# A change to a kernel

A Trainium2 kernel in raw Bass. Each change is traced through the code before it is run; then its result is given, and at the end why.

## The inputs

From the reference program:

~~~python
kernel_name = 'mk_hybrid_d1_jaxref_r8_bd9ab5'
~~~

The reference program's inputs, by name, type and shape:

~~~text
L0_attn_a_x: float32 [4, 1024, 256]
L0_attn_a_lora_start_indices: int32 [4]
L0_attn_a_Wq: float32 [256, 256]
L0_attn_a_Aq: float32 [4, 16, 256]
L0_attn_a_Bq: float32 [4, 256, 16]
L0_attn_a_Wk: float32 [256, 256]
L0_attn_a_Ak: float32 [4, 16, 256]
L0_attn_a_Bk: float32 [4, 256, 16]
L0_attn_a_Wv: float32 [256, 256]
L0_attn_a_Av: float32 [4, 16, 256]
L0_attn_a_Bv: float32 [4, 256, 16]
L0_attn_a_Wo: float32 [256, 256]
L0_attn_a_Ao: float32 [4, 16, 256]
L0_attn_a_Bo: float32 [4, 256, 16]
L0_attn_b_w_in: float32 [256, 1288]
L0_attn_b_conv_w: float32 [768, 4]
L0_attn_b_conv_b: float32 [768]
L0_attn_b_dt_bias: float32 [8]
L0_attn_b_A_log: float32 [8]
L0_attn_b_D: float32 [8]
L0_attn_b_norm_w: float32 [512]
L0_attn_b_w_out: float32 [512, 256]
L0_ffn_Wr: float32 [256, 4]
L0_ffn_br: float32 [4]
L0_ffn_Wg: float32 [4, 256, 1024]
L0_ffn_Wu: float32 [4, 256, 1024]
L0_ffn_Wd: float32 [4, 1024, 256]
~~~

## The kernel

This version passes the check below. Parts that the changes do not touch are left out, as marked.

~~~python
from contextlib import ExitStack
import numpy as np
import concourse.bass as bass
from concourse import mybir
F32 = mybir.dt.float32
F32R = mybir.dt.float32r
BF16 = mybir.dt.bfloat16
I32 = mybir.dt.int32
U32 = mybir.dt.uint32
ALU = mybir.AluOpType
ACT = mybir.ActivationFunctionType
AX = mybir.AxisListType.X
P = 128
BATCH, SEQ, D = 4, 1024, 256
# ... lines 15 to 17 left out
HEADS, DH = 16, 16
GROUP = 4
GROUPS = HEADS // GROUP
ADAPTERS, RANK = 4, 16
EXPERTS, FF = 4, 1024
# ... lines 23 to 28 left out
class Semaphores:
    def __init__(self, nc, ctx):
        self.nc, self.ctx, self.held = nc, ctx, {}
    def __call__(self, name):
        if name not in self.held:
            self.held[name] = self.ctx.enter_context(self.nc.semaphore(name))
# ... lines 35 to 42 left out
class Steps:
    def __init__(self, eng, sem, base=0):
        self.eng, self.sem, self.base, self.n = eng, sem, base, 0
    def __call__(self, ins, wait=True):
        ins.then_inc(self.sem, 1)
        self.n += 1
        if wait:
            self.eng.wait_ge(self.sem, self.base + self.n)
def row_stats(nc, step, tiles, stats, mean_var, var_eps, done):
    for t, x in enumerate(tiles):
        step(nc.vector.bn_stats(stats[:, t], x), wait=t + 1 == len(tiles))
    step(nc.vector.memset(var_eps, 0.0), wait=False)
# ... lines 55 to 59 left out
def attention(nc, X, C, A):
    HALF = T // 2
    UNITS = BATCH * GROUPS
    BUFS = 5
    RING = 7
    BANKS = 4
# ... lines 66 to 71 left out
    NC = len(CHUNKS)
    TOTAL = 2 * UNITS * NC
# ... lines 74 to 81 left out
    def issued_after(N):
        return CUTS[N + 1]
# ... lines 84 to 87 left out
    def cut(at):
        whole = int(at)
        return min(TOTAL, 2 * NC * whole + sum(x <= at - whole for x in chunk_at) // 2 * 2)
    CUTS = [cut(1 + LEAD)] + [cut(1 + U + LEAD + core_at[n]) for U in range(UNITS) for n in range(CORE)]
    def max_piece_after(p):
        N = next(N for N in range(-1, UNITS * CORE) if issued_after(N) >= (p + 1) * NC)
        return N + 2
    MAX_AT = {}
    for p in range(2, 2 * UNITS):
        MAX_AT.setdefault(max_piece_after(p), []).append(p)
    LORA_AT, XT_AT, OUT_AT, QK_AT, V_AT, LORA_O_AT = (1, 4, 9), (6, 7, 12, 13), (15, 17, 19, 21), (3, 5, 7, 9), (3, 5, 7, 9), 13
    def pieces_after(U, n):
        b, s = U // GROUPS, U % GROUPS
        found = [("max", p) for p in MAX_AT.get(U * CORE + n, [])]
        if s == 0 and b + 1 < BATCH and n in LORA_AT:
            found.append(("lora", b + 1, LORA_AT.index(n)))
        if s == 0 and b + 1 < BATCH and n in XT_AT:
            found.append(("xt", b + 1, XT_AT.index(n)))
        if s == 0 and b >= 1 and n in OUT_AT:
            found.append(("out", b - 1, OUT_AT.index(n)))
        if s % 2 == 1 and b + 1 < BATCH and n in QK_AT:
            found.append(("qk", 2 * b + 2 + s // 2, QK_AT.index(n)))
        if s == 2 and b + 1 < BATCH and n in V_AT:
            found.append(("v", b + 1, V_AT.index(n)))
# ... lines 112 to 114 left out
    EARLY = ([("lora", 0, m) for m in range(2)] + [("xt", 0, i) for i in range(4)] + [("qk", 0, i) for i in range(4)] +
             [("lora", 0, m) for m in (2, 3)] + [("v", 0, i) for i in range(4)])
    AMID = {9: ("qk", 1, 0), 17: ("qk", 1, 1), 25: ("qk", 1, 2), 29: ("max", 0), 33: ("qk", 1, 3), 55: ("max", 1)}
    LATE = [("out", BATCH - 1, i) for i in range(4)]
    entries = list(EARLY)
    for k in range(CUTS[0]):
        entries.append(("chunk", k))
        if k in AMID:
            entries.append(AMID[k])
    for U in range(UNITS):
        for n in range(CORE):
            N = U * CORE + n
            entries += [("chunk", k) for k in range(issued_after(N - 1), issued_after(N))]
            entries += pieces_after(U, n)
    entries += LATE
    BANK = {e: i % BANKS for i, e in enumerate(entries)}
    BY_DVE = [e for e in entries if e[0] in ("lora", "out")]
    BY_ACT = [e for e in entries if e[0] in ("xt", "qk", "v", "max")]
    PIECES = [e for e in entries if e[0] != "chunk"]
    PIECE_NO = {e: i for i, e in enumerate(PIECES)}
    ACT_NO = {e: i for i, e in enumerate(BY_ACT)}
    DVE_NO = {e: i for i, e in enumerate(BY_DVE)}
    SELECTS = ([(0, m) for m in range(4)] + [(1, m) for m in range(3)] + [(2, m) for m in range(3)] + [(1, 3)] +
               [(3, m) for m in range(3)] + [(2, 3), (3, 3)])
    SELECT_NO = {e: i for i, e in enumerate(SELECTS)}
    BEFORE = {e: entries[i - BANKS] for i, e in enumerate(entries) if i >= BANKS}
    assert len(BANK) == len(entries)
    with ExitStack() as held, ExitStack() as ctx:
        sems = Semaphores(nc, held)
        def sb(name, shape, dt=F32):
            return ctx.enter_context(nc.sbuf_tensor("a_" + name, shape, dt))
        def sem(name):
            return sems("a_" + name)
        ps_e = ctx.enter_context(nc.psum_tensor("a_ps_e", [P, HEAD_BANKS, 512], F32))
        ps_m = ctx.enter_context(nc.psum_tensor("a_ps_m", [P, BANKS, 512], F32))
        ps_a = ctx.enter_context(nc.psum_tensor("a_ps_a", [P, 512], F32))
# ... lines 151 to 159 left out
        a_cat = sb("a_cat", [64, 4, D])
        low_and_less = sb("low_and_less", [P, 4, D])
        a_sel = low_and_less[0:64]
        w_t = sb("w_t", [P, 4, DT, D])
        b_t = sb("b_t", [64, 4, D])
        w_eff = sb("w_eff", [P, DT, 4, D])
# ... lines 166 to 172 left out
        xn = sb("xn", [P, HALF, D])
        x_t = sb("x_t", [P, DT, SEQ])
        raw = sb("raw", [P, 4, 512])
        swapped = sb("swapped", [P, 2, 512])
        high = sb("high", [P, 2, 512])
        low = sb("low", [P, 2, 512])
        q_st = sb("q_st", [P, BUFS, SEQ], F32R)
        k_st = sb("k_st", [P, BUFS, SEQ], F32R)
        vals = sb("vals", [P, 2, T, (HEADS + 1) * 17])
        peak = sb("peak", [P, 2, 2, T, 2])
        less = sb("less", [P, 2, 2 * T])
        less_t = low_and_less[64:64 + 2 * T, 0].rearrange("p (a q) -> p a q", a=2)
        stats = C["stats"]
        scr = [nc.dram_tensor(f"a_scr_{n}", (2, HEADS // 2, 4, DH, SEQ), F32, kind="Internal").ap() for n in "qk"]
        sums_d = nc.dram_tensor("a_sums", (2, 2, 2, GROUP, 512), F32, kind="Internal").ap()
        inverse_d = nc.dram_tensor("a_inverse", (2, 2, 2 * GROUP, 512), F32, kind="Internal").ap()
# ... lines 189 to 197 left out
        rotated, high_ready, low_ready = sem("rotated"), sem("high_ready"), sem("low_ready")
        scr_out = [sem(f"scr_out{i}") for i in range(2)]
        pair_in = [C["sems"](f"rows_pair{i}") for i in range(BUFS)]
        rows_in = [C["sems"](f"rows_top{i}") for i in range(BUFS)]
        score_ps, chunk_max, less_ready = sem("score_ps"), sem("chunk_max"), sem("less_ready")
        shifted_ps, exp_done, masked, pv_done, acc_sb = (
            sem(n) for n in ("shifted_ps", "exp_done", "masked", "pv_done", "acc_sb"))
        sums_out = [sem(f"sums_out{c}") for c in range(2)]
        out_in = [sem(f"out_in{c}") for c in range(2)]
        sums_in = [sem(f"sums_in{c}") for c in range(2)]
        inverse_out = [sem(f"inverse_out{c}") for c in range(2)]
        den_in = [sem(f"den_in{c}") for c in range(2)]
# ... lines 210 to 215 stand in the diff
            x = A["x"]
            for m, name in enumerate("qkvo"):
                sp.dma_start(w_nat[:, m], A["W" + name].rearrange("(t p) d -> p t d", p=P)).then_inc(w_in, 16)
            for half in range(2):
                sp.dma_start(X[:, half * HALF:(half + 1) * HALF], x[:, half * HALF:(half + 1) * HALF]
                             ).then_inc(x_in[0], 16)
            for m, name in enumerate("qkvo"):
                for t in range(2):
                    sp.dma_start(b_nat[:, m, t], A["B" + name][:, t * P:(t + 1) * P, :].rearrange("e p r -> p e r")
                                 ).then_inc(b_in, 16)
            sp.wait_ge(scr_ready, 2)
            for n in range(2):
                for par in range(2):
                    for half in range(2):
                        sp.dma_start(scr[n][par, :, 2, :, half * 512:(half + 1) * 512],
                                     high[:, n]).then_inc(scr_filled, 16)
            def swap(blk, i):
                sp.wait_ge(piece_act, ACT_NO["qk", blk, i] + 1)
                if blk >= 1 or i >= 2:
# ... lines 235 to 247 stand in the diff
                sp.dma_start(sums_d[(U // 2) % 2, c, U % 2], acc[16:P:32, c]).then_inc(sums_out[c], 16)
                if b >= 1 and g < 2:
                    sp.wait_ge(piece_ps, PIECE_NO["out", b - 1, 3] + 1)
                for u in range(GROUP):
                    at = 64 * (g % 2) + DH * u
# ... lines 253 to 265 left out
            def spread_inverse(B, c):
                sp.wait_ge(inverse_out[c], 16 * (B + 1))
                if B >= 1:
                    sp.wait_ge(normed, 2 * B - 1 + c)
                sp.dma_start(den[:, c], inverse_d[B % 2, c].unsqueeze(1).to_broadcast([2 * GROUP, DH, 512])
                             ).then_inc(den_in[c], 16)
# ... lines 272 to 284 stand in the diff
                for n in range(CORE):
                    if U >= 1 and n == 2:
                        collect(U - 1, 1)
                    if U >= 2 and U % 2 == 0 and n == 4:
                        gather_sums(U - 1, 1)
                    if U >= 2 and U % 2 == 0 and n == 8:
                        store_inverse(U // 2 - 1, 1)
                    if U >= 2 and U % 2 == 0 and n == 10:
                        spread_inverse(U // 2 - 1, 1)
# ... lines 294 to 302 stand in the diff
                        gather_sums(U, 0)
                    if n == 18 and U % 2 == 1:
                        store_inverse(U // 2, 0)
                    if n == 20 and U % 2 == 1:
                        spread_inverse(U // 2, 0)
            collect(UNITS - 1, 1)
            gather_sums(UNITS - 1, 1)
            store_inverse(UNITS // 2 - 1, 1)
            spread_inverse(UNITS // 2 - 1, 1)
            sp.wait_ge(normed, UNITS)
        @block.vector
        def _(dve):
# ... lines 315 to 334 left out
            def norm(b, t):
# ... lines 336 to 341 left out
                nc.vector.tensor_scalar(xn[:, t % HALF], X[:, b * T + t], mean_var[:, b * T + t, 0:1],
                                        rstd[:, b * T + t:b * T + t + 1], ALU.subtract, ALU.mult).then_inc(xn_ready, 1)
            def merge(b, m):
# ... lines 345 to 348 left out
                nc.vector.tensor_tensor(w_eff[:, :, m, :], w_t[:, m], ps_m[:, BANK[e]].rearrange("p (t o) -> p t o", t=DT),
                                        ALU.add).then_inc(piece_dve, 1)
            def add_out(b, i):
                e = "out", b, i
                dve.wait_ge(piece_ps, PIECE_NO[e] + 1)
                to = X[:, b * T + 2 * i:b * T + 2 * i + 2]
                nc.vector.tensor_tensor(to, to, ps_m[:, BANK[e]].rearrange("p (t d) -> p t d", t=2), ALU.add
                                        ).then_inc(piece_dve, 1)
            def maxima(k0, k1):
                for k in range(k0, k1):
                    p, (i, c, r) = k // NC, CHUNKS[k % NC]
                    bank, w = BANK["chunk", k], width(k)
                    dve.wait_ge(score_ps, k + 1)
                    if c == i // HALF:
                        nc.vector.tensor_tensor_reduce(ps_m[:, bank, 0:w], ps_m[:, bank, 0:w], causal[:, 512 - w:], 1.0,
                                                       MASKED, ALU.add, ALU.max, peak[:, p % 2, r, i, c:c + 1]
                                                       ).then_inc(chunk_max, 1)
                    else:
                        nc.vector.tensor_reduce(peak[:, p % 2, r, i, c:c + 1], ps_m[:, bank, 0:w], AX, ALU.max
                                                ).then_inc(chunk_max, 1)
                    if k % NC == NC - 1:
                        fold(p)
            def fold(p):
                at = peak[:, p % 2]
                dve.wait_ge(chunk_max, (p + 1) * NC)
# ... lines 374 to 376 left out
                nc.vector.tensor_scalar(less[:, p % 2].rearrange("p (r t) -> p r t", r=2), at[:, :, :, 0], -1.0, None,
# ... lines 378 to 381 left out
            def turn_first(i):
                half = slice(i // 2 * 512, i // 2 * 512 + 512)
                dve.wait_ge(swap_in[i], 32)
                nc.vector.tensor_tensor(raw[:, i], raw[:, i], rope[:, 0, half], ALU.mult).then_inc(dve_step, 1)
                step(nc.vector.tensor_tensor(swapped[:, i % 2], swapped[:, i % 2], rope[:, 1, half], ALU.mult),
# ... lines 387 to 389 left out
                nc.vector.tensor_tensor(raw[:, i], raw[:, i], swapped[:, i % 2], ALU.add).then_inc(rotated, 1)
# ... lines 391 to 408 left out
            for U in range(UNITS):
                b, g = U // GROUPS, U % GROUPS
                more = b + 1 < BATCH
                for n in range(CORE):
                    N = U * CORE + n
                    maxima(issued_after(N - 1), issued_after(N))
                    if g == 0 and more and n in LORA_AT:
                        merge(b + 1, LORA_AT.index(n))
                    if g == 2 and b >= 1 and n == LORA_O_AT:
                        merge(b, 3)
                    if g == 0 and b >= 1 and n in OUT_AT:
                        add_out(b - 1, OUT_AT.index(n))
                    if g == 0 and more and n in (2, 3, 8, 10):
                        t = 2 * (2, 3, 8, 10).index(n)
# ... lines 423 to 428 left out
            invert(UNITS // 2 - 1, 1)
# ... lines 430 to 433 left out
        def _(pool):
            nc.gpsimd.memset(high[:, 0], 0.0).then_inc(scr_ready, 1)
            nc.gpsimd.memset(high[:, 1], 1.0).then_inc(scr_ready, 1)
# ... lines 437 to 440 left out
            def select(b, m):
                if b >= 1:
                    pool.wait_ge(piece_ps, PIECE_NO["lora", b - 1, m] + 1)
                nc.gpsimd.tensor_tensor(a_sel[:, m], a_cat[:, m], picked[:, 3, b:b + 1].to_broadcast([64, D]), ALU.mult
                                        ).then_inc(selected, 1)
            def rotate(blk, i, part):
                half = slice(i // 2 * 512, i // 2 * 512 + 512)
                base = (4 * (blk - 1) + i) * 2
                if part == 0:
                    pool.wait_ge(swap_in[i], 32 * (blk + 1))
                    nc.gpsimd.tensor_tensor(raw[:, i], raw[:, i], rope[:, 0, half], ALU.mult).then_inc(pool_step, 1)
                elif part == 1:
                    nc.gpsimd.tensor_tensor(swapped[:, i % 2], swapped[:, i % 2], rope[:, 1, half], ALU.mult
                                            ).then_inc(pool_step, 1)
                else:
                    pool.wait_ge(pool_step, base + 2)
# ... lines 457 to 463 stand in the diff
                    pool.wait_ge(scr_out[k], 96 * (blk + 1))
                if p == 0:
                    pool.wait_ge(scr_filled, 16 * 8)
                if p >= BUFS:
                    pool.wait_ge(shifted_ps, ((p - BUFS) // 2 + 1) * 2 * CORE)
                for n, to in enumerate((q_st, k_st)):
                    pool.dma_start(to[:, p % BUFS, :],
                                   scr[n][blk % 2, 2 * (p % 4):2 * (p % 4) + 2].rearrange("h c d q -> (h c d) q")
                                   ).then_inc(pair_in[p % BUFS], 16)
            def put_rows(p):
                pool.wait_ge(piece_act, ACT_NO["max", p] + 1)
                pool.wait_ge(chunk_max, (p + 1) * NC)
                for r in range(2):
                    pool.dma_start(q_st[64 * r + 32:64 * r + 33, p % BUFS, :],
                                   less_t[r * T:(r + 1) * T, p % 2, :]).then_inc(rows_in[p % BUFS], 16)
# ... lines 479 to 504 left out
            for i in range(4):
                for part in range(3):
                    rotate(1, i, part)
# ... lines 508 to 513 left out
            ROPE_AT = {6: (0, 0), 7: (0, 1), 8: (0, 2), 9: (1, 0), 10: (1, 1), 11: (1, 2), 12: (2, 0), 13: (2, 1),
                       14: (2, 2), 15: (0, 3), 17: (1, 3), 19: (3, 0), 21: (3, 1), 23: (3, 2)}
            for U in range(UNITS):
                b, g = U // GROUPS, U % GROUPS
                more = b + 1 < BATCH
                for n in range(CORE):
                    if DIAG[n // 2]:
                        mask(U, n)
                    if g % 2 == 1 and more and n in ROPE_AT:
                        i, part = ROPE_AT[n]
                        if part < 3:
                            rotate(2 * b + 2 + g // 2, i, part)
                        else:
                            remainder(2 * b + 2 + g // 2, i)
                    if g % 2 == 0 and U >= 2 and (U - 1) // GROUPS + 1 < BATCH and n in (1, 4):
                        remainder((U - 1) // GROUPS * 2 + 2 + (U - 1) % GROUPS // 2, 2 + (1, 4).index(n))
                    if n == 0 and U >= 1 and U + 1 < UNITS:
                        load(2 * (U + 1) + 1)
                    if n == 14 and U + 2 < UNITS:
# ... lines 533 to 543 left out
            scale(UNITS // 2 - 1, 1)
        @block.scalar
        def _(act):
            def evacuate(e):
                act.wait_ge(piece_ps, PIECE_NO[e] + 1)
                what, k, i = e[0], e[1], e[-1]
                bank = ps_m[:, BANK[e]]
                if what == "xt":
                    if k >= 1 and i == 0:
                        act.wait_ge(piece_ps, max(PIECE_NO["qk", 2 * k - 1, 3], PIECE_NO["v", k - 1, 3]) + 1)
                    nc.scalar.copy(x_t[:, i % 2, i // 2 * 512:i // 2 * 512 + 512], bank).then_inc(piece_act, 1)
                elif what == "qk":
                    if k >= 1:
                        act.wait_ge(low_ready, 4 * (k - 1) + i + 1)
                    nc.scalar.copy(raw[:, i], bank).then_inc(piece_act, 1)
                elif what == "v":
                    if k >= 2 and i == 0:
                        act.wait_ge(pv_done, (k - 1) * GROUPS * NS)
                    if k == 0 and i == 0:
                        act.wait_ge(ones_ready, 1)
                    to = vals[:, k % 2, 2 * i:2 * i + 2].rearrange("p t (h c) -> p t h c", c=17)[:, :, 0:HEADS, 0:DH]
                    nc.scalar.copy(to, bank.rearrange("p (t h d) -> p t h d", t=2, h=HEADS)).then_inc(piece_act, 1)
                else:
                    if k >= 2:
                        act.wait_ge(rows_in[(k - 2) % BUFS], 32 * ((k - 2) // BUFS + 1))
                    nc.scalar.copy(less_t[:, k % 2], bank[0:2 * T, 0:P]).then_inc(piece_act, 1)
            def round_high(blk, i):
                act.wait_ge(rotated, 4 * blk + i + 1)
                if blk == 0 and i == 0:
# ... lines 573 to 579 stand in the diff
                    act.wait_ge(sums_out[c], 16 * U)
                    act.wait_ge(out_in[c], 64 * U)
                nc.scalar.copy(acc[:, c], ps_a[:]).then_inc(acc_sb, 1)
            def exponential(U, n):
                N = U * CORE + n
                if N >= RING:
# ... lines 586 to 591 left out
            act.dma_start(starts_i[:], A["starts"].rearrange("(a n) -> a n", a=1).to_broadcast([64, ADAPTERS])
                          ).then_inc(tables_in, 16)
            for m, name in enumerate("qkvo"):
                act.dma_start(a_cat[:, m], A["A" + name].rearrange("e r d -> (e r) d")).then_inc(tables_in, 16)
            for m in range(4):
                act.wait_ge(wt_ps, m + 1)
                nc.scalar.copy(w_t[:, m], ps_e[:, m % HEAD_BANKS, :].rearrange("p (t d) -> p t d", t=DT)).then_inc(wt_sb, 1)
            act.dma_start(rope[:], A["rope"]).then_inc(rope_in, 16)
            for m in range(4):
                act.wait_ge(wt_ps, 5 + m)
                nc.scalar.copy(b_t[:, m], ps_e[0:64, (4 + m) % HEAD_BANKS, 0:D]).then_inc(wt_sb, 1)
# ... lines 603 to 608 left out
            for k in range(CUTS[0]):
                if k in AMID:
                    evacuate(AMID[k])
                if k in (25, 33, 41, 49):
                    round_high(1, (25, 33, 41, 49).index(k))
            for U in range(UNITS):
                b, g = U // GROUPS, U % GROUPS
                more = b + 1 < BATCH
                for n in range(CORE):
# ... lines 618 to 625 left out
                    if g % 2 == 1 and more and n in (11, 14, 21):
                        round_high(2 * b + 2 + g // 2, (11, 14, 21).index(n))
                    if g % 2 == 0 and U >= 2 and (U - 1) // GROUPS + 1 < BATCH and n == 2:
                        round_high((U - 1) // GROUPS * 2 + 2 + (U - 1) % GROUPS // 2, 3)
            take_sums(UNITS - 1, 1)
        @block.tensor
        def _(pe):
            ident = C["ident"]
            pe.wait_ge(w_in, 16 * 4)
            for m in range(4):
                if m >= HEAD_BANKS:
                    pe.wait_ge(wt_sb, m - HEAD_BANKS + 1)
                for d in range(DT):
                    for o in range(2):
                        last = nc.tensor.transpose(ps_e[:, m % HEAD_BANKS, d * D + o * P:d * D + o * P + P],
# ... lines 641 to 649 left out
            def bank_of(e):
                if e in BEFORE:
                    old = BEFORE[e]
                    if old[0] == "chunk":
                        pe.wait_ge(chunk_max, old[1] + 1)
# ... lines 655 to 658 left out
                return ps_m[:, BANK[e]]
            def low_rank(b, m):
# ... lines 661 to 664 left out
                for d in range(DT):
                    last = nc.tensor.matmul(bank[:, d * D:(d + 1) * D], a_sel[:, m, d * P:(d + 1) * P], b_t[:, m],
                                            start=(d == 0), stop=(d == DT - 1), skip_group_check=True)
                last.then_inc(piece_ps, 1)
            def turn_x(b, i):
                bank = bank_of(("xt", b, i))
                d, half = i % 2, i // 2
                pe.wait_ge(xn_ready, b * T + half * HALF + HALF)
# ... lines 673 to 675 left out
            def project(blk, i):
                bank = bank_of(("qk", blk, i))
                b, k, m, half = blk // 2, blk % 2, i % 2, i // 2
                pe.wait_ge(piece_act, ACT_NO["xt", b, 2 * half + 1] + 1)
                pe.wait_ge(piece_dve, DVE_NO["lora", b, m] + 1)
                for d in range(DT):
                    last = nc.tensor.matmul(bank, w_eff[:, d, m, k * P:(k + 1) * P],
                                            x_t[:, d, half * 512:(half + 1) * 512], start=(d == 0), stop=(d == DT - 1))
                last.then_inc(piece_ps, 1)
            def values(b, i):
# ... lines 686 to 688 left out
                for t in range(2):
                    for d in range(DT):
                        last = nc.tensor.matmul(bank[:, t * D:(t + 1) * D], x_t[:, d, (2 * i + t) * P:(2 * i + t + 1) * P],
                                                w_eff[:, d, 2], start=(d == 0), stop=(d == DT - 1))
                last.then_inc(piece_ps, 1)
            def project_out(b, i):
# ... lines 695 to 697 left out
                for t in range(2):
                    for d in range(DT):
                        last = nc.tensor.matmul(bank[:, t * D:(t + 1) * D],
# ... lines 701 to 703 left out
            def turn_less(p):
                bank = bank_of(("max", p))
                pe.wait_ge(less_ready, p + 1)
                nc.tensor.transpose(bank[0:2 * T, 0:P], less[:, p % 2], ident).then_inc(piece_ps, 1)
# ... lines 708 to 720 left out
            def scores(k):
                p, (i, c, _) = k // NC, CHUNKS[k % NC]
                banks = [bank_of(("chunk", k + r)) for r in range(2)]
                if k % NC == 0:
                    pe.wait_ge(pair_in[p % BUFS], 32 * (p // BUFS + 1))
                w = width(k)
                for r in range(2):
                    nc.tensor.matmul(banks[r][:, 0:w], q_st[rows(r), p % BUFS, i * P:(i + 1) * P],
                                     k_st[rows(r), p % BUFS, 512 * c:512 * c + w], start=True, stop=True
                                     ).then_inc(score_ps, 1)
            def shifted(U, n):
# ... lines 732 to 734 left out
                if n < 2:
                    pe.wait_ge(rows_in[p % BUFS], 32 * (p // BUFS + 1))
                if N >= 1:
                    pe.wait_ge(exp_done, max(2 * N + 2 - HEAD_BANKS, 1))
                for r in range(2):
                    nc.tensor.matmul(ps_e[:, (2 * N + r) % HEAD_BANKS, q0:], k_st[rows(r), p % BUFS, j * P:(j + 1) * P],
                                     q_st[rows(r), p % BUFS, 512 * c + q0:512 * (c + 1)], start=True, stop=True
                                     ).then_inc(shifted_ps, 1)
            def weigh(U, m):
                c, j = STEPS[m]
                b, g = U // GROUPS, U % GROUPS
# ... lines 746 to 750 left out
                    pe.wait_ge(acc_sb, 2 * U + c)
                q0 = begin(m)
                for u in range(GROUP):
                    h = g * GROUP + u
                    last = nc.tensor.matmul(ps_a[32 * u:32 * u + 32, q0:], vals[:, b % 2, j, 17 * h:17 * h + 32],
# ... lines 756 to 761 stand in the diff
                scores(k)
                if k + 1 in AMID:
                    piece(AMID[k + 1])
            for U in range(UNITS):
                for n in range(CORE):
                    N = U * CORE + n
                    shifted(U, n)
                    for k in range(issued_after(N - 1), issued_after(N), 2):
                        scores(k)
                    for e in pieces_after(U, n):
# ... lines 772 to 777 stand in the diff
                piece(e)
        ctx.close()
        sems.clear("a_")
def routed_ffn(nc, X, C, F, name):
    FT = FF // P
    HALVES = 2
    PER = NT // HALVES
    XE = 4
    MARKS = 3
    with ExitStack() as held, ExitStack() as ctx:
        sems = Semaphores(nc, held)
        def sb(n, shape, dt=F32):
            return ctx.enter_context(nc.sbuf_tensor(name + n, shape, dt))
        def sem(n):
            return sems(name + n)
        ps_g = ctx.enter_context(nc.psum_tensor(name + "ps_g", [P, 2, 512], F32))
        ps_u = ctx.enter_context(nc.psum_tensor(name + "ps_u", [P, 2, 512], F32))
        ps_h = ctx.enter_context(nc.psum_tensor(name + "ps_h", [P, 2, 512], F32))
        ps_x = ctx.enter_context(nc.psum_tensor(name + "ps_x", [P, 512], F32))
        ps_y = ctx.enter_context(nc.psum_tensor(name + "ps_y", [P, 512], F32))
        w_gu = sb("w_gu", [P, EXPERTS, DT, 2, FF])
        w_hi = sb("w_hi", [P, EXPERTS, DT, 2 * FF], F32R)
        w_d = sb("w_d", [P, EXPERTS, FT, D])
        w_r = sb("w_r", [P, DT, 32])
        lanes = sb("lanes", [P, 1 + P])
        b_r = sb("b_r", [P, EXPERTS])
# ... lines 804 to 806 left out
        logits = sb("logits", [P, NT, EXPERTS])
        w_sums = sb("w_sums", [P, EXPERTS])
        shift = sb("shift", [P, NT, EXPERTS])
        best = sb("best", [P, NT])
        expd = sb("expd", [P, NT, EXPERTS])
        top_w = sb("top_w", [P, NT])
        hot = sb("hot", [P, NT, EXPERTS])
        taken = sb("taken", [P, NT])
        hot_b = sb("hot_b", [P, NT, EXPERTS], BF16)
# ... lines 816 to 818 left out
        upto = sb("upto", [P, NT, EXPERTS])
        place = sb("place", [P, NT, EXPERTS])
        over = sb("over", [P, EXPERTS, NT])
        tiles = sb("tiles", [P, EXPERTS])
        first = sb("first", [P, EXPERTS])
# ... lines 824 to 845 left out
        hid_t = flat[:, 0:FF]
        rows = flat[:, FF:FF + 2 * D].rearrange("p (a d) -> p a d", a=2)
        xe = flat[:, free:free + XE * D].rearrange("p (a d) -> p a d", a=XE)
        xe_n = flat[:, free + XE * D:free + (XE + 2) * D].rearrange("p (a d) -> p a d", a=2)
        gate, hid = (flat[:, free + (XE + 2) * D + FF * k:free + (XE + 2) * D + FF * (k + 1)] for k in range(2))
        xe_hi = sb("xe_hi", [P, D], F32R)
        xe_lo = sb("xe_lo", [P, D], F32R)
        warm = sb("warm", [P, 1])
        loaded, saved, cleared, wd_in = (sem(n) for n in ("loaded", "saved", "cleared", "wd_in"))
        w_in = [sem(f"w_in{e}") for e in range(EXPERTS)]
# ... lines 856 to 874 left out
        PIECES = [(e, d) for e in range(EXPERTS) for d in range(DT)]
# ... lines 876 to 878 left out
        block = ctx.enter_context(nc.Block())
        @block.sync
        def _(sp):
            sp.wait_ge(cleared, 1)
            sp.dma_start(w_r[:, :, 0:EXPERTS], F["Wr"].rearrange("(t p) e -> p t e", p=P)).then_inc(loaded, 16)
            sp.dma_start(b_r[:], F["br"].rearrange("(a e) -> a e", a=1).to_broadcast([P, EXPERTS])).then_inc(loaded, 16)
            sp.dma_start(lanes[:], F["lanes"]).then_inc(loaded, 16)
            for e in range(EXPERTS):
                for k, w in enumerate(("Wg", "Wu")):
# ... lines 888 to 892 left out
            for e in range(EXPERTS):
                sp.dma_start(w_d[:, e], F["Wd"][e].rearrange("(t p) d -> p t d", p=P)).then_inc(wd_in, 16)
# ... lines 895 to 901 left out
        def _(dve):
# ... lines 903 to 907 left out
            step(nc.vector.tensor_copy(before_b[:], C["before"]))
# ... lines 909 to 915 left out
            def lower(n):
                e, d = PIECES[n]
                dve.wait_ge(hi_ready, n + 1)
                nc.vector.tensor_tensor(columns(e)[:, d].bitcast(F32R), columns(e)[:, d], w_hi[:, e, d].bitcast(F32),
                                        ALU.subtract).then_inc(lo_ready, 1)
            for b in range(BATCH):
                moments(b)
            def all_experts(v):
                return v.unsqueeze(2).to_broadcast([P, NT, EXPERTS])
            dve.wait_ge(sums_ps, 1)
            nc.vector.tensor_copy(w_sums[:], ps_y[:, 0:EXPERTS]).then_inc(sums_taken, 1)
# ... lines 927 to 929 left out
            per_tile = [P, NT, EXPERTS]
# ... lines 931 to 933 left out
            step(nc.vector.tensor_tensor(shift[:], b_r[:].unsqueeze(1).to_broadcast(per_tile), shift[:], ALU.subtract))
            def scores(h):
                some = slice(h * PER, (h + 1) * PER)
                dve.wait_ge(turned_ps, h + 1)
                step(nc.vector.tensor_tensor(
                    logits[:, some].rearrange("p (u k) e -> p u k e", k=4),
                    (ps_x, ps_y)[h][:].rearrange("p (k u c) -> p u k c", k=4, u=4)[:, :, :, 0:EXPERTS],
                    rstd[:, some].rearrange("p (u k) -> p u k", k=4).unsqueeze(3).to_broadcast([P, 4, 4, EXPERTS]),
# ... lines 942 to 950 left out
            nc.vector.tensor_tensor(logits[:], logits[:], all_experts(best[:]), ALU.subtract).then_inc(shifted, 1)
# ... lines 952 to 960 left out
            for e in range(EXPERTS):
                step(nc.vector.tensor_tensor_scan(upto[:, :, e], ones[:], totals[:, :, e], 0.0, ALU.mult, ALU.add),
                     wait=e + 1 == EXPERTS)
# ... lines 964 to 1030 left out
            def center(j):
# ... lines 1032 to 1034 left out
                nc.vector.tensor_scalar(xe_n[:, j % 2], xe[:, j % XE], xe_mv[:, j % 2, 0:1], xe_rs[:, j % 2:j % 2 + 1],
                                        ALU.subtract, ALU.mult).then_inc(xe_normed, 1)
            def take(j):
                dve.wait_ge(xe_ps, j + 1)
                nc.vector.tensor_copy(xe_hi[:], ps_x[:, 0:D]).then_inc(xe_sb, 1)
# ... lines 1040 to 1124 left out
        def _(act):
            def raise_high(n):
                e, d = PIECES[n]
                act.wait_ge(w_in[e], 32)
                nc.scalar.copy(w_hi[:, e, d], columns(e)[:, d]).then_inc(hi_ready, 1)
            def turned(g):
# ... lines 1131 to 1133 left out
                nc.scalar.copy(xn_t[:, :, g % 4], (ps_g, ps_u)[g % 2][:]).then_inc(xt_sb, 1)
            def take_logits(h):
# ... lines 1136 to 1138 left out
                nc.scalar.copy(logits_t, ps_h[:, h]).then_inc(logits_sb, 1)
# ... lines 1140 to 1161 left out
            def hidden(j):
                act.wait_ge(ht_ps, j + 1)
                nc.scalar.copy(hid_t[:, 512:1024], ps_h[:, 1]).then_inc(ht_hi, 1)
# ... lines 1165 to 1168 left out
        def _(pe):
# ... lines 1170 to 1233 left out
            def up(j, e):
# ... lines 1235 to 1238 left out
                for k, ps, done in ((0, ps_g, gate_ps), (1, ps_u, up_ps)):
                    for c in range(FF // 512):
                        col = k * FF + c * 512
                        high = w_hi[:, bass.ds(e, 1), :, col:col + 512]
                        low = w_gu[:, bass.ds(e, 1), :, k, c * 512:(c + 1) * 512].bitcast(F32R)
# ... lines 1244 to 1252 left out
            def down(j, e):
                pe.wait_ge(ht_lo, j + 1)
                pe.wait_ge(ht_hi, j + 1)
                if j == 0:
                    pe.wait_ge(wd_in, 16 * EXPERTS)
# ... lines 1258 to 1287 left out
def mamba(nc, X, C, M):
# ... lines 1289 to 1294 left out
    with ExitStack() as ctx:
        def sb(n, shape, dt=F32):
            return ctx.enter_context(nc.sbuf_tensor("m_" + n, shape, dt))
        def sem(n):
            return C["sems"]("m_" + n)
        def ps(n, banks=1):
            return ctx.enter_context(nc.psum_tensor("m_ps_" + n, [P, banks, 512], F32))
# ... lines 1302 to 1401 left out
        def _(dve):
# ... lines 1403 to 1452 left out
            def sums(b):
# ... lines 1454 to 1461 left out
                nc.vector.tensor_tensor(acs[:, 1], two[:, 1], acs[:, 0], ALU.subtract).then_inc(sums_ready, 1)
# ... lines 1463 to 1539 left out
        def _(pool):
            pool.wait_ge(stats_ready, 1)
            inverse_root(nc, rstd[:], var_eps[:], C).then_inc(rstd_ready, 1)
            def keep(b, t):
                N = b * T + t
                pool.wait_ge(xn_ready, N + 1)
                nc.gpsimd.tensor_tensor(X[:, N], X[:, N], xn[:, t], ALU.add).then_inc(xn_added, 1)
# ... lines 1547 to 1586 left out
        def _(act):
            def turned_x(b, i):
# ... lines 1589 to 1592 left out
                nc.scalar.copy(xn_t[:, i % 2, i // 2 * 512:i // 2 * 512 + 512], ps_r[:, 1]).then_inc(xt_sb, 1)
# ... lines 1594 to 1631 left out
            def keys(b, t):
# ... lines 1633 to 1636 left out
                nc.scalar.copy(b_tok[:], ps_b[:, 0, P:2 * P]).then_inc(b_ready, 1)
# ... lines 1638 to 1643 left out
            def turned(N):
# ... lines 1645 to 1647 left out
                nc.scalar.copy(y_t[:], ps_r[:, 0]).then_inc(yt_sb, 1)
# ... lines 1649 to 1654 left out
            for b in range(BATCH):
# ... lines 1656 to 1675 left out
                for t in range(T):
# ... lines 1677 to 1682 left out
                    if b + 1 < BATCH and t in XT_AT:
                        turned_x(b + 1, XT_AT.index(t))
# ... lines 1685 to 1689 left out
        def _(pe):
            ident = C["ident"]
            def turn_x(b, i):
                d, half = i % 2, i // 2
                pe.wait_ge(xn_ready, b * T + (half + 1) * HALF)
                if i >= 1:
                    pe.wait_ge(xt_sb, 4 * b + i)
                for t in range(HALF):
                    one = nc.tensor.transpose(ps_r[:, 1, t * P:(t + 1) * P], xn[:, half * HALF + t, d * P:(d + 1) * P],
# ... lines 1699 to 1709 left out
            def channels(b, n):
                c = ORDER[n]
                for k, bank in enumerate((ps_y, ps_o)):
# ... lines 1713 to 1789 left out
            def output(N):
# ... lines 1791 to 1793 left out
                for k in range(ZT):
                    one = nc.tensor.matmul(ps_z[:, 0, 0:D], y_t[:, k * P:(k + 1) * P], w_out[:, k], start=(k == 0),
# ... lines 1796 to 1801 left out
            for b in range(BATCH):
# ... lines 1803 to 1818 left out
                for t in range(T):
# ... lines 1820 to 1833 left out
                    if b + 1 < BATCH and t in XT_AT:
                        turn_x(b + 1, XT_AT.index(t))
# ... lines 1836 to 1853 left out
    table[:, 5 * P + 1:5 * P + 1 + SLOTS] = np.arange(SLOTS)
    table[:, 5 * P + 1 + SLOTS:5 * P + 1 + SLOTS + NT] = P * np.arange(NT)
    table[:, CONSTS - 1] = -0.5
    lanes = np.concatenate([i[:, None], np.tile(i[None, :], (P, 1))], 1).astype(np.float32)
    return {"const_table": table, "const_rope": rope, "const_lanes": lanes}
# ... lines 1859 to 1867 stand in the diff
            "upto": table[:, 4 * P:5 * P],
            "minus_half": table[:, CONSTS - 1:CONSTS],
            "adapter": table[:, 5 * P:5 * P + 1],
            "slot_no": table[:, 5 * P + 1:5 * P + 1 + SLOTS],
            "tile_tokens": table[:, 5 * P + 1 + SLOTS:CONSTS - 1],
# ... lines 1873 to 1878 stand in the diff
            def _(sp):
                sp.dma_start(table[:], I["const_table"]).then_inc(begun, 16)
                sp.wait_ge(begun, 16)
        for phase in phases:
            phase(nc, X, C, I, out)
# ... lines 1884 to 1889 stand in the diff
    def phase(nc, X, C, I, out):
        F = {k: I["L0_ffn_" + k] for k in ("Wr", "br", "Wg", "Wu", "Wd")}
        F["lanes"] = I["const_lanes"]
        F["x_rows"] = nc.dram_tensor(which + "x_rows", (NT * P, D), F32, kind="Internal").ap()
        F["turn"] = ("g1_", "g2_").index(which)
        F["y_rows"] = (nc.dram_tensor(which + "y_rows", (NT * P, D), F32, kind="Internal").ap() if F["turn"] == 0
# ... lines 1896 to 1898 left out
def phase_mamba(nc, X, C, I, out):
    mamba(nc, X, C, {k: I["L0_attn_b_" + k]
                     for k in ("w_in", "conv_w", "conv_b", "dt_bias", "A_log", "D", "norm_w", "w_out")})
PHASES = [phase_attention, phase_ffn("g1_"), phase_mamba, phase_ffn("g2_")]
def kernel(**inputs):
# ... lines 1904 to 1907 left out
    I = {k: nc.dram_tensor(k, a.shape, mybir.dt.from_np(a.dtype), kind="ExternalInput").ap()
         for k, a in arrays.items()}
    out = nc.dram_tensor("out", (BATCH, SEQ, D), F32, kind="ExternalOutput").ap()
    program(nc, I, out, PHASES)
    return run_bass_kernel_spmd(nc, [arrays], core_ids=[0]).results[0]["out"]
~~~

## The check

Each version is built for the chip and then run in the instruction-level simulator with its race detector on. The run must end, and the outputs must be finite and agree with the reference within bounds. A version can fail by a data race, a semaphore race, a deadlock, NaN or inf, wrong values, a read of memory that it has not written, or a refusal by the build. The simulator fills memory that was never written with NaN and refuses most reads of bytes that still belong to an earlier tile. The race detector takes semaphore waits and drains, with what follows from them, as order. Queue order serves between TensorE's matmuls and transposes, except in the row-tile case below; on another engine it does not order a compute instruction's write after an earlier compute instruction's read, whatever the distance. It also counts as data races, when nothing orders them, two engines on one PSUM bank and 32-partition quadrant, reads included; two matmuls from different row tiles of one tiling mode into one bank and quadrant; and two Pool instructions in which different Q7 cores both read or both write the same 16 partitions, the cores being counted from each operand's start partition. A wait on an engine's compute instruction covers its earlier compute instructions. Most reads of SBUF or PSUM bytes last written under another tensor's name are refused, padding included.

## Change 1, to the kernel above

~~~diff
--- before.py
+++ after.py
@@ -210,6 +210,16 @@
         inverted, normed = sem("inverted"), sem("normed")
         def rows(r):
             return slice(64 * r, 64 * r + 64)
+        def parts(blk, i):
+            return high[:, i % 2], low[:, i % 2]
+        def keep(eng, blk, i):
+            eng.wait_ge(low_ready, 4 * blk + i + 1)
+            n, half = i % 2, i // 2
+            to = scr[n][blk % 2, :, :, :, half * 512:(half + 1) * 512]
+            hi, lo = parts(blk, i)
+            for c, part in enumerate(((hi, hi, None, lo), (hi, lo, None, hi))[n]):
+                if part is not None:
+                    eng.dma_start(to[:, c], part).then_inc(scr_out[i % 2], 16)
         block = ctx.enter_context(nc.Block())
         @block.sync
         def _(sp):
@@ -235,13 +245,6 @@
                     sp.wait_ge(rotated, 4 * blk + i - 1)
                 for odd in range(2):
                     sp.dma_start(swapped[1 - odd:P:2, i % 2], raw[odd:P:2, i]).then_inc(swap_in[i], 16)
-            def keep(blk, i):
-                sp.wait_ge(low_ready, 4 * blk + i + 1)
-                n, half = i % 2, i // 2
-                to = scr[n][blk % 2, :, :, :, half * 512:(half + 1) * 512]
-                for c, part in enumerate(((high, high, None, low), (high, low, None, high))[n]):
-                    if part is not None:
-                        sp.dma_start(to[:, c], part[:, i % 2]).then_inc(scr_out[i % 2], 16)
             def collect(U, c):
                 sp.wait_ge(acc_sb, 2 * U + c + 1)
                 b, g = U // GROUPS, U % GROUPS
@@ -272,13 +275,13 @@
             for i in range(4):
                 swap(0, i)
             for i in range(4):
-                keep(0, i)
+                keep(sp, 0, i)
             for b in range(1, BATCH):
                 sp.dma_start(X[:, b * T:(b + 1) * T], x[:, b * T:(b + 1) * T]).then_inc(x_in[b], 16)
             for i in range(4):
                 swap(1, i)
             for i in range(4):
-                keep(1, i)
+                keep(sp, 1, i)
             for U in range(UNITS):
                 b, g = U // GROUPS, U % GROUPS
                 more = b + 1 < BATCH
@@ -294,9 +297,9 @@
                     if g % 2 == 1 and more and n in (4, 6, 8, 11):
                         swap(2 * b + 2 + g // 2, (4, 6, 8, 11).index(n))
                     if g % 2 == 1 and more and n in (17, 19):
-                        keep(2 * b + 2 + g // 2, (17, 19).index(n))
+                        keep(sp, 2 * b + 2 + g // 2, (17, 19).index(n))
                     if g % 2 == 0 and U >= 2 and (U - 1) // GROUPS + 1 < BATCH and n in (3, 6):
-                        keep((U - 1) // GROUPS * 2 + 2 + (U - 1) % GROUPS // 2, 2 + (3, 6).index(n))
+                        keep(sp, (U - 1) // GROUPS * 2 + 2 + (U - 1) % GROUPS // 2, 2 + (3, 6).index(n))
                     if n == (22 if g == 0 else 11):
                         collect(U, 0)
                     if n == 13 and U % 2 == 1:
@@ -457,7 +460,8 @@
                     nc.gpsimd.tensor_tensor(raw[:, i], raw[:, i], swapped[:, i % 2], ALU.add).then_inc(rotated, 1)
             def remainder(blk, i):
                 pool.wait_ge(high_ready, 4 * blk + i + 1)
-                nc.gpsimd.tensor_tensor(low[:, i % 2], raw[:, i], high[:, i % 2], ALU.subtract).then_inc(low_ready, 1)
+                hi, lo = parts(blk, i)
+                nc.gpsimd.tensor_tensor(lo, raw[:, i], hi, ALU.subtract).then_inc(low_ready, 1)
             def load(p):
                 blk = p // 4
                 for k in range(2):
@@ -573,7 +577,7 @@
                     act.wait_ge(scr_filled, 16 * 8)
                 if blk >= 1 or i >= 2:
                     act.wait_ge(scr_out[i % 2], 48 * (2 * blk + i // 2))
-                nc.scalar.copy(high[:, i % 2].bitcast(F32R), raw[:, i]).then_inc(high_ready, 1)
+                nc.scalar.copy(parts(blk, i)[0].bitcast(F32R), raw[:, i]).then_inc(high_ready, 1)
             def take_sums(U, c):
                 act.wait_ge(pv_done, U * NS + (FIRST_HALF, SECOND_HALF)[c])
                 if U >= 1:
@@ -756,6 +760,12 @@
                                             probs[:, (U * CORE + 2 * m + u // 2) % RING, u % 2, q0:], start=(j == 0),
                                             stop=(j == HALF * (c + 1) - 1), tile_position=(0, 32 * u))
                 last.then_inc(pv_done, 1)
+            last_bank = BANK["chunk", TOTAL - 1]
+            assert all(BANK[e] != last_bank for e in entries[entries.index(("chunk", TOTAL - 1)) + 1:-len(LATE)])
+            def keep_warm():
+                pe.wait_ge(chunk_max, TOTAL)
+                nc.tensor.matmul(ps_m[:, last_bank], q_st[:, (2 * UNITS - 1) % BUFS, 0:P],
+                                 k_st[:, (2 * UNITS - 1) % BUFS, 0:512], start=True, stop=True)
             for e in EARLY:
                 piece(e)
             for k in range(0, CUTS[0], 2):
@@ -772,6 +782,8 @@
                         piece(e)
                     if n % 2 == 0 and N >= 4:
                         weigh((N - 4) // CORE, (N - 4) % CORE // 2)
+                    if N >= 2 and issued_after(N - 2) == TOTAL:
+                        keep_warm()
             for m in (NS - 2, NS - 1):
                 weigh(UNITS - 1, m)
             for e in LATE:
@@ -1859,9 +1871,12 @@
 CONSTS = 5 * P + 1 + SLOTS + NT + 1
 def program(nc, I, out, phases):
     with ExitStack() as ctx:
+        with ExitStack() as under:
+            hid = [under.enter_context(nc.sbuf_tensor("hidden_" + k, [P, FF], F32R)) for k in ("high", "less")]
         X = ctx.enter_context(nc.sbuf_tensor("x_res", [P, NT, D], F32))
         table = ctx.enter_context(nc.sbuf_tensor("table", [P, CONSTS], F32))
         C = {
+            "hid": hid,
             "ident": table[:, 0:P],
             "neg": table[:, P:3 * P].rearrange("p (a k) -> p a k", a=2),
             "before": table[:, 3 * P:4 * P],
@@ -1873,6 +1888,7 @@
         }
         C["stats"] = ctx.enter_context(nc.sbuf_tensor("row_statistics", [P, NT, 6], F32))
         C["sems"] = Semaphores(nc, ctx)
+        C["wd_rows"] = nc.dram_tensor("down_rows", (EXPERTS * P, 2 * FF // P * D), F32, kind="Internal").ap()
         C["begun"] = begun = ctx.enter_context(nc.semaphore("begun"))
         with nc.Block() as block:
             @block.sync
@@ -1884,6 +1900,7 @@
 def phase_attention(nc, X, C, I, out):
     A = {k: I["L0_attn_a_" + k] for k in ("Wq", "Wk", "Wv", "Wo", "Aq", "Ak", "Av", "Ao", "Bq", "Bk", "Bv", "Bo")}
     A["x"] = I["L0_attn_a_x"].rearrange("b (t p) d -> p (b t) d", p=P)
+    A["Wd"] = I["L0_ffn_Wd"]
     A["starts"], A["rope"] = I["L0_attn_a_lora_start_indices"], I["const_rope"]
     attention(nc, X, C, A)
 def phase_ffn(which):
~~~

### Trace

1. The diff, hunk by hunk.
   - `parts(blk, i)` returns `high[:, i % 2], low[:, i % 2]`. `keep(eng, blk, i)` is lifted out of the sync block, takes the engine, and uses `scr`, `low_ready` and `scr_out`.
   - The old sync-local `keep` goes; its four call sites pass `sp`.
   - `remainder` (Pool) and `round_high` (ScalarE) take their operands from `parts`.
   - `keep_warm` is new on TensorE: a wait on `chunk_max`, then a matmul of `q_st` and `k_st`, buffer `(2 * UNITS - 1) % BUFS`, into bank `last_bank` of `ps_m`. An assert over `entries` comes with it.
   - The unit loop calls `keep_warm` when `issued_after(N - 2) == TOTAL`.
   - `program`: two SBUF tensors `hidden_high` and `hidden_less`, stored in `C["hid"]`.
   - `program`: DRAM tensor `down_rows` in `C["wd_rows"]`.
   - `phase_attention`: `A["Wd"]`.

2. Does the lifted `keep` move the same bytes with the same waits? For blk 0, i=0: n=0, half=0, wait `low_ready` >= 1, DMAs of (hi, hi, lo) to c=0,1,3, each +16 on `scr_out[0]`, 48 in all. For i=3: n=1, half=1, wait 4, parts (hi, lo, hi), 48 on `scr_out[1]`. The removed version waited on the same `4 * blk + i + 1` and used `high[:, i % 2]`. `round_high` still waits `48 * (2 * blk + i // 2)`, which is 48 for blk 0, i=2. `load` still waits `96 * (blk + 1)`, two keeps of 48. The counts agree.

3. Do `remainder` and `round_high` keep their operands? `lo, raw[:, i], hi` is the old triple, and `parts(blk, i)[0].bitcast(F32R)` is the old `high[:, i % 2].bitcast(F32R)`. Same engines, same increments. Nothing moves here.

4. Are the `hidden_*` tensors dangerous? The `under` stack closes before `X` is allocated, so their 2 x 4096 bytes per partition may lie under `X`. No printed line reads or writes `C["hid"]`, and the diff adds no other use. `wd_rows` and `A["Wd"]` are likewise only stored. With no access there is no overlap to order.

5. Is the `keep_warm` matmul legal in shape? Stationary `q_st[:, 1, 0:P]` is 128 x 128 and moving `k_st[:, 1, 0:512]` is 128 x 512 (2 * 16 - 1 = 31, 31 % 5 = 1), both F32R. The output is 512 fp32 columns, one 2 KiB bank, as the Trainium skill's PSUM page permits for one matmul. `load` fills all (h c d) = 2 * 4 * 16 = 128 partitions, so nothing unwritten is read. `scores` for p=31 has already waited on `pair_in[1]` earlier on the same queue, which orders that load.

6. Can the bank be in someone else's use? The last chunk sits in `last_bank`; `pe.wait_ge(chunk_max, TOTAL)` puts the matmul after VectorE's last read of it. Entries after that chunk and before LATE are kept off the bank by the assert. LATE's own use comes later on the TensorE queue, and no `keep_warm` follows. Repeated matmuls into the bank are TensorE after TensorE with full 128-row operands. The bank closes.

7. Who else writes `q_st` buffer 1 once the chunks are done? No load of a later pair exists, since p=36 is beyond 31. But `put_rows(p)` does: `pool.dma_start(q_st[64 * r + 32:64 * r + 33, p % BUFS, :], less_t[...])`. For p=31 it writes partitions 32 and 96 of buffer 1, all 1024 columns. `keep_warm` reads every partition, columns 0:128, so rows 32 and 96 are shared. The question is whether anything orders them.

8. The waits of `put_rows(31)`: `piece_act` at `ACT_NO["max", 31] + 1`, and `chunk_max` at `32 * NC`, which is TOTAL since `TOTAL = 2 * UNITS * NC`. The second protects the `scores` reads of these rows, because a chunk's maximum follows its matmul. It does not cover `keep_warm`, which itself starts only after `chunk_max` reaches TOTAL and increments nothing.

9. Could the `piece_act` wait cover it? That needs `turn_less(31)` to be behind the `keep_warm` matmul on TensorE. `max_piece_after(31)` takes the first N with `issued_after(N) >= 32 * NC`, which is TOTAL; call it N0, and returns N0 + 2. So `("max", 31)` is in `pieces_after` of trip N0 + 2. `keep_warm` first runs where `issued_after(N - 2) == TOTAL`, which is the same trip N0 + 2. Within the trip the order is `shifted`, `scores`, the pieces, possibly `weigh`, then `keep_warm`. Thus `turn_less(31)` is issued before `keep_warm`. By the `piece_act` wait alone, ScalarE can evacuate it and Pool can start the DMA with `keep_warm` not yet finished. No wait of `put_rows(31)` itself puts the read before the write.

10. Could the opposite order hold, the read after the DMA? TensorE waits on `rows_in[p % BUFS]` only in `shifted`, under `if n < 2`. The fill of `rows_in[1]` for p=31 depends on `put_rows(31)`, hence on `turn_less(31)`. A wait for that count before `turn_less(31)` on the same queue would hang, so the passing kernel has the wait in a later trip than N0 + 2. The trip's `shifted` precedes its pieces, so the earliest place for it is trip N0 + 3. The first `keep_warm`, in trip N0 + 2, is therefore ahead of it. LEAD and `core_at` are left out, but this argument does not need their values.

11. Do the middle and last trips matter? Once `shifted(15, 0..1)` has waited for the rows, later `keep_warm` matmuls are after the DMA and are ordered. Only the ones before that wait can lie on the open side. The matmul's values go to a bank nobody reads before LATE's `project_out`, whose groups start with `start=(d == 0)`, so the output would not be spoiled; the hazard is the unordered access itself.

12. Does this stop the run in some other way earlier? `keep_warm` waits on `chunk_max` TOTAL, and VectorE produces that from scores already issued on TensorE, so no cycle of waits forms. No semaphore gains a new increment. The rows read hold written data in either order, zeros from the `high[:, 0]` fill or the maxima, so no NaN arises.

13. Weighing: the `parts`/`keep` refactor and the stored tensors change nothing that runs. The one fault is the `keep_warm` read of `q_st` partitions 32 and 96, buffer 1, against the Pool-issued DMA of `put_rows(31)`. Neither the wait in `keep_warm` nor those in `put_rows` relate them. The forecast is a data race in SBUF reported in the attention phase.

Verdict before the run: it fails with a data race (chance of passing: 4 in 100).

### Result

The version failed with a data race.

~~~text
RaceCondition: Single-core race (core 0)
WRITE(a_q_st) without proper synchronization with prior op READ(a_q_st) which is PE instruction #2523, but this WRITE is only synchronized with PE instructions through #2515. The current op is SDMA packets on SWDGE queue 0 (qPoolDynamic) engines 0,1,2,3,4,5,6,7,8,9,10,11,12,13,14,15 (#126 on engine 0).
Prior Instruction I-10580 :  PE Matmult wait:S[a_chunk_max]>=768 out=[dt.float32@a_ps_m_set+1024:[[2048, 128], [1, 512]]] in=[dt.float32r@a_k_st_set+1024:[[5120, 128], [1, 512]], dt.float32r@a_q_st_set+1024:[[5120, 128], [1, 128]]] start_tensor_calc=True stop_tensor_calc=True tile_size=(128, 128) tile_position=(0, 0) 
Current Instruction I-3706 :  PL DMACopy wait:S[a_chunk_max]>=768 out=[dt.float32r@a_q_st_set+164864:[[5120, 1], [128, 8], [1, 128]]] in=[dt.float32@a_low_and_less_set+65664:[[1024, 8], [1, 1], [1, 128]]] queue=qPoolDynamic mode=Copy oob_is_err=True cce_op=AluOpType.bypass single_packet=False ant_dge_precooked=False  update:S[rows_top1]+=16
~~~

## Trying a fix

Steps 7 to 10 found this. WRITE I-3706 is put_rows(31), r = 0: offset 164864 = 32 * 5120 + 1024, partition 32, buffer 1. READ I-10580 is `keep_warm`, #2523, beyond #2515. The stationary needs rows nobody rewrites; `k_st`, which `put_rows` never touches, has them without a wait.

~~~diff
--- before.py
+++ after.py
@@ -765,5 +765,5 @@
             def keep_warm():
                 pe.wait_ge(chunk_max, TOTAL)
-                nc.tensor.matmul(ps_m[:, last_bank], q_st[:, (2 * UNITS - 1) % BUFS, 0:P],
+                nc.tensor.matmul(ps_m[:, last_bank], k_st[:, (2 * UNITS - 1) % BUFS, 0:P],
                                  k_st[:, (2 * UNITS - 1) % BUFS, 0:512], start=True, stop=True)
             for e in EARLY:
~~~

Both operands now come from `k_st` buffer 1, last written by the load of pair 31, which `scores` awaited through `pair_in[1]`. Shape, dtype, bank and counts stay, and all 128 partitions hold finite data. The product is never read. The remaining risk is a second fault hidden by the first, such as a use of bank 2 or of the unused tensors in left-out lines; the `chunk_max` wait and the assert make a bank fault unlikely. Chance of passing: 91 in 100.

The patched version passed the check.

The run confirms that the race is gone and that no second fault lay behind it; the patched version was not run on a chip. The patch cures the fault: `keep_warm` no longer reads rows that a later DMA writes. It adds no wait and gives up no part of the change, since the product is discarded. That `put_rows` leaves `k_st` alone rests on its printed lines; those after them are left out. No other printed place needs mending.

## Why change 1 failed

The rule, from the check's text: on engines without queue order between them, a write must be ordered after the earlier read by waits or drains, or by what follows from them. A wait shared by both sides starts both and orders neither. Before the change, the TensorE reads of pair 31 in these `q_st` rows ahead of the piece were those of `scores`, and `chunk_max` covered them, because each chunk's maximum follows its matmul.

On a chip only the discarded product could vary, provided that `project_out` restarts that bank with a start flag, which overwrites by the Trainium skill's PSUM page; the lines that hold its flags are left out. That was not run.

The trace in hindsight. The forecast was right. Steps 8, 9 and 10 support it: the wait on `chunk_max` does not cover the filler, the `piece_act` wait does not either because the piece precedes the first `keep_warm` within one trip, and no wait puts the reported read after the DMA. Step 10 argues around the left-out lines of `shifted`. The patched version's pass agrees with steps 5 and 6 on the shape and the bank. Step 11's remark that the output is not spoiled was not run by itself, and the `start=(d == 0)` that it quotes for `project_out` is not in the printed lines of that function.

To carry over. When a filler matmul is added that signals nothing, list every later write to the buffer it reads, small row DMAs included, and check that the waits order each such write against the filler itself, in one direction or the other, and not only against the reads that stood there before.
